# A change to a kernel

A Trainium2 kernel in raw Bass. Each change is traced through the code before it is run; then its result is given, and at the end why.

## The inputs

From the reference program:

~~~python
kernel_name = 'mk_recurrent_d1_jaxref_r8_3e0b0f'
~~~

The reference program's inputs, by name, type and shape:

~~~text
L0_attn_x: float32 [8, 512, 128]
L0_attn_Wq: float32 [128, 128]
L0_attn_Wk: float32 [128, 128]
L0_attn_Wv: float32 [128, 128]
L0_attn_Wo: float32 [128, 128]
L0_attn_compressibility: float32 [16, 1, 1]
L0_attn_phase_threshold: float32 [16, 1, 1]
L0_ffn_norm1_w: float32 [128]
L0_ffn_norm2_w: float32 [128]
L0_ffn_wq: float32 [128, 128]
L0_ffn_wk: float32 [128, 128]
L0_ffn_wv: float32 [128, 128]
L0_ffn_wo: float32 [128, 128]
L0_ffn_router_w: float32 [128, 8]
L0_ffn_sh_gate: float32 [128, 256]
L0_ffn_sh_up: float32 [128, 256]
L0_ffn_sh_down: float32 [256, 128]
L0_ffn_e_gate: float32 [8, 128, 256]
L0_ffn_e_up: float32 [8, 128, 256]
L0_ffn_e_down: float32 [8, 256, 128]
~~~

## The kernel

This version passes the check below. Parts that the changes do not touch are left out, as marked.

~~~python
import concourse.bass as bass
from concourse import mybir
from contextlib import ExitStack
B, L, D = 8, 512, 128
H, HD = 16, 8
E, F = 8, 256
NE = E + 1
NT = L // 128
NG = H // 4
VW = 12
NFH = F // 128
PAIRS = [(0, 0), (0, 1), (0, 2), (1, 0), (1, 1), (2, 0)]
HP = H // 2
HALF = 64
ROW_ADD = HD * len(PAIRS)
RUNS = {"X": (0, 4), "Y": (4, 6), "F": (4, 6), "Z": (6, 8)}
MASKED = -10000.0
NEVER = -1e30
STAGE1 = [(g, "all", [j]) for g in range(NG) for j in range(NT)]
STAGE2 = [(g, kind, js) for g in range(NG) for kind, js in (("first", [0]), ("second", [1]), ("rest", [3, 2]))]
ATTENTION = STAGE1 + STAGE2
N1, UNITS = len(STAGE1), len(ATTENTION)
SLOTS = 4
def width(n):
    _g, kind, js = ATTENTION[n]
    return L if kind == "all" else sum(L - 128 * j for j in js)
MAX = {run: [("first" if run == "F" else "max", 2 * hp + r, t) for hp in range(*pairs) for t in range(NT) for r in range(2)] for run, pairs in RUNS.items()}
EXPERT, END = UNITS, UNITS + NE
PLACES = {n: [] for n in range(END + 1)}
def spread(work, counts):
    at = 0
    for n, count in counts.items():
        PLACES[n] += work[at:at + count]
        at += count
    assert at == len(work)
spread(MAX["F"], {0: 1, 1: 4, 2: 4, 3: 4, 4: 3})
spread(MAX["Z"], {1: 1, 2: 2, 3: 2, 4: 2, 5: 2, 6: 3, 7: 2, 8: 2})
PLACES[5].insert(0, "maxT_F")
PLACES[9] += ["maxT_Z"]
PLACES[16] += ["xnT", "hT"]
PLACES[17] += ["Q2"]
# ... lines 42 to 50 left out
PLACES[EXPERT] += ["suffix"]
PLACES[EXPERT + 1] += [("oT1", 0), "combT", ("oT1", 1)]
PLACES[EXPERT + 3] += [("oT1", 2), ("oT1", 3)]
spread(MAX["X"], {EXPERT + e: n for e, n in enumerate((0, 4, 6, 6, 6, 6, 4))})
spread(MAX["Y"], {EXPERT + 6: 2, EXPERT + 7: 7, EXPERT + 8: 7})
PLACES[EXPERT + 4].insert(2, "V1")
PLACES[EXPERT + 4].insert(4, "ctxT1")
PLACES[EXPERT + 5].insert(2, "proj1")
PLACES[EXPERT + 7].insert(2, "maxT_X")
PLACES[END - 1] += ["maxT_Y"]
PLACES[END] += ["outT"]
AHEAD = {"xnT", "hT", "Q2", "K2", "V2", "Q1", "K1", "V1", "maxT_X", "maxT_Y", *MAX["X"], *MAX["Y"]}
FIRST_ROW = {"maxT_F", *MAX["F"]}
class Uses:
    def __init__(self, own, following, before=(0, 0), first=False):
        done = set() if own else {"maxT_Y", *MAX["Y"]}
        self.places = {n: [w for w in work if (first if w in FIRST_ROW else following if w in AHEAD else own) and w not in done]
                       for n, work in PLACES.items()}
        self.order = [w for n in sorted(self.places) for w in self.places[n]]
        self.at = {name: n for n, name in enumerate(self.order)}
        self.total = [(len(self.order) + 1) // 2, len(self.order) // 2]
        self.before = before
# ... lines 73 to 75 left out
    def row(self, it):
        later = Uses.__new__(Uses)
        later.places, later.order, later.at, later.total = self.places, self.order, self.at, self.total
        later.before = tuple(b + it * t for b, t in zip(self.before, self.total))
        return later
FIRST = Uses(False, True)
ROW0 = Uses(True, True, FIRST.total, True)
LOOP = Uses(True, True, tuple(f + r for f, r in zip(FIRST.total, ROW0.total)))
ROWS = [ROW0] + [LOOP.row(it - 1) for it in range(1, B - 1)] + [Uses(True, False, LOOP.row(B - 2).before)]
S_USES = UNITS + NE
O_USES = (2 * NG // 2 + 1, 2 * NG // 2)
WEIGHED = 2 * len(STAGE2)
DOWNS = NE + 1
DEPTH = 3
SPLIT_STEPS = 8
def program(nc, x, par, n1w, n2w, w1, w2, router, w_gu, w_dn, out):
# ... lines 92 to 94 left out
    with ctx_:
        def sb(name, shape, t=fp32):
            return ctx_.enter_context(nc.sbuf_tensor(name, shape, t))
        def sem(name):
            return ctx_.enter_context(nc.semaphore(name))
        xin = sb("xin", [128, NT, D])
        xres = sb("xres", [128, NT, D])
# ... lines 102 to 107 left out
        xnT = sb("xnT", [128, L])
        hT = sb("hT", [128, L])
# ... lines 110 to 112 left out
        sT = sb("sT", [128, L])
        gT = h2T
        corr = h2T[:, :].rearrange("p (t d) -> p t d", t=NT)
        split = [sb(f"split{i}", [128, L]) for i in range(2)]
        parts = [sb(f"parts{i}", [128, 3, L], bf16) for i in range(2)]
        stack = {n: sb("stack" + n, [128, HP, L], bf16) for n in ("Q2", "K2", "Q1", "K1")}
        KX = sb("KX", [128, 2, RUNS["Y"][1], L], bf16)
        V2 = sb("V2", [128, NT, H, VW])
        V1 = sb("V1", [128, NT, H, VW])
        PT = sb("PT", [128, SLOTS, 4 * L])
        AB = [PT[:, i, 0:NFH * L] for i in range(DEPTH)]
        CB = sb("CB", [128, E, L])
        OS = sb("OS", [128, NG, L])
# ... lines 126 to 132 left out
        n1s = sb("n1s", [128, 1])
# ... lines 134 to 141 left out
        mh = {run: sb("mh" + run, [128, 2, n], bf16) for run, n in count.items()}
# ... lines 143 to 146 left out
        rinv = sb("rinv", [128, 3, NT])
        newton = sb("newton", [128, 2, NT])
        ssum = sb("ssum", [128, NT])
        rden = sb("rden", [128, NT, H])
        dsum = sb("dsum", [128, NT, H])
        dcorr = sb("dcorr", [128, NT, H])
        cneg = sb("cneg", [128, H])
# ... lines 154 to 177 left out
        scratch = {n: nc.dram_tensor("scr" + n, [3, 128, L], bf16).ap() for n in stack}
        weights_of = nc.dram_tensor("scrC", [E, L], fp32).ap()
        def pb(name, cols):
            return ctx_.enter_context(nc.psum_tensor(name, [128, cols], fp32))
        S = [pb("S0", 1024), pb("S1", 1024)]
        O = [pb("O0", 512), pb("O1", 512)]
        M = [pb("M0", 512), pb("M1", 512)]
        s_full, s_read = [sem("s_full0"), sem("s_full1")], [sem("s_read0"), sem("s_read1")]
        m_full, m_read = [sem("m_full0"), sem("m_full1")], [sem("m_read0"), sem("m_read1")]
        o_read = [sem("o_read0"), sem("o_read1")]
# ... lines 188 to 192 left out
        down_done = sem("down_done")
# ... lines 194 to 196 left out
        parts_ready, prod_ready = sem("parts_ready"), sem("prod_ready")
        max_ready = {run: sem("max_ready" + run) for run in RUNS}
# ... lines 199 to 201 left out
        row_in = {run: sem("row_in" + run) for run in RUNS}
        xin_in, xres_in, written = sem("xin_in"), sem("xres_in"), sem("written")
# ... lines 204 to 206 left out
        dve_step, pool_step = sem("dve_step"), sem("pool_step")
        passed = sem("passed")
        carried = sem("carried")
        gated = sem("gated")
        cleared, shaped, counted, kset, setup, tau_step = (
            sem(n) for n in ("cleared", "shaped", "counted", "kset", "setup", "tau_step"))
        x_t = x.rearrange("b (t p) d -> b p t d", p=128)
        out_t = out.rearrange("b (t p) d -> b p t d", p=128)
        block = ctx_.enter_context(nc.Block())
        def full(u, name):
            k, n = u(name)
            return m_full[k], n + 1
        def read(u, name):
            k, n = u(name)
            return m_read[k], n + 2
# ... lines 222 to 224 left out
        def wait_apart(engine, semaphore, value):
            engine.wait_ge(semaphore, value)
            engine.sem_inc(passed, 1)
# ... lines 228 to 232 left out
        def _(sp):
# ... lines 234 to 238 left out
            def restack(names, first, bt):
                for i, name in enumerate(names):
                    sp.wait_ge(parts_ready, bt * 4 + first + i + 1)
                    sp.dma_start(scratch[name].rearrange("a p n -> p a n"), parts[(first + i) % 2][:, :, :]).then_inc(stored[name], 16)
                for name in names:
                    side = 0 if name[0] == "Q" else 1
                    sp.wait_ge(stored[name], bt * 16 + 16)
                    if name == "K2":
                        for r in range(2):
                            for c, pair in enumerate(PAIRS):
                                sp.dma_start(KX[HALF * r + HD * c:HALF * r + HD * c + HD, r, :, :],
                                             scratch[name][pair[1]].rearrange("(h r d) n -> r d h n", r=2, d=HD)[r][:, 0:RUNS["Y"][1], :])\
                                    .then_inc(stacked_KX, 16)
                    for r in range(2):
                        for c, pair in enumerate(PAIRS):
                            sp.dma_start(stack[name][HALF * r + HD * c:HALF * r + HD * c + HD, :, :],
                                         scratch[name][pair[side]].rearrange("(h r d) n -> r d h n", r=2, d=HD)[r])\
                                .then_inc(stacked[name], 16)
            def maxima_rows(run):
                per, (p0, p1) = count[run] // 2, RUNS[run]
                for part in range(2):
                    for r in range(2):
                        at, i = HALF * r + ROW_ADD + part, 2 * part + r
                        sp.dma_start(stack["Q2"][at:at + 1, p0:p1, :].rearrange("o h (t n) -> o (h t) n", n=128),
                                     mT[run][i * per:(i + 1) * per, :]).then_inc(row_in[run], 16)
            def prepare(u, bt, it=None):
                if it is None:
                    restack(("Q2", "K2"), 0, bt)
                    sp.wait_ge(setup, 2)
                    restack(("Q1", "K1"), 2, bt)
                else:
                    for k in range(2):
                        wait_apart(sp, s_full[k], it * S_USES + N1)
                    restack(("Q2",), 0, bt)
                    restack(("K2",), 1, bt)
                    for k in range(2):
                        wait_apart(sp, s_full[k], it * S_USES + UNITS)
                    spread_weights(u, it)
                    restack(("Q1",), 2, bt)
                    restack(("K1",), 3, bt)
                for run in ("X",) if it is None else ("X", "Y"):
                    wait_apart(sp, *read(u, "maxT_" + run))
                    maxima_rows(run)
            def spread_weights(u, it):
                wait_apart(sp, *read(u, "combT"))
                sp.dma_start(weights_of, cT[:, :]).then_inc(cb_stored, 16)
                wait_apart(sp, cb_stored, it * 16 + 16)
                for e in range(E):
                    sp.dma_start(CB[:, e, :], weights_of[e:e + 1, :].broadcast_to([128, L])).then_inc(cb_full[e], 16)
            def row(u, it, following):
                if following:
                    wait_apart(sp, h_ready, it + 1)
                    sp.dma_start(xin[:, :, :], x_t[bass.ds(it + 1, 1)].rearrange("o p t d -> (o p) t d")).then_inc(xin_in, 16)
                sp.dma_start(xres[:, :, :], x_t[bass.ds(it, 1)].rearrange("o p t d -> (o p) t d")).then_inc(xres_in, 16)
                for run in ("F", "Z") if it == 0 else ("Z",):
                    wait_apart(sp, *read(u, "maxT_" + run))
                    maxima_rows(run)
                if following:
                    prepare(u, it + 1, it)
                else:
                    spread_weights(u, it)
                wait_apart(sp, *read(u, "outT"))
                sp.dma_start(out_t[bass.ds(it, 1)].rearrange("o p t d -> (o p) t d"), xres[:, :, :]).then_inc(written, 16)
                wait_apart(sp, written, it * 16 + 16)
            sp.wait_ge(kset, 3)
            prepare(FIRST, 0)
            for it in range(B):
# ... lines 306 to 345 left out
            def row(u, it, following):
                wait_apart(pool, xn_ready, it + 1)
                wait_apart(pool, down_done, it * DOWNS + DEPTH)
                g.tensor_scalar(x1[:, :, :], xn[:, :, :], 1.0, None, ALU.mult).then_inc(carried, 1)
                for n in range(N1, UNITS):
                    if following and n == 18:
                        steps = split_steps(u, "Q2", it + 1, True)
                    if following and n == 21:
                        steps = split_steps(u, "K2", it + 1, True)
                    if following and 18 <= n < 24:
                        next(steps)
                for e in range(1, NE - 1):
                    if following and e < 3:
                        for _step in split_steps(u, ("Q1", "K1")[e - 1], it + 1, True):
                            pass
                    weigh_expert(it, e)
# ... lines 362 to 372 left out
        def _(act):
# ... lines 374 to 386 left out
            def evacuate(u, name, dst, **scale):
                k, _n = u(name)
                act.wait_ge(*full(u, name))
                a.activation(dst, M[k][0:dst.shape[0], 0:dst.shape[-1]], ACT.Identity, **scale).then_inc(m_read[k], 1)
# ... lines 391 to 406 left out
            def take(u, name, bt):
                if name[:5] == "maxT_":
                    evacuate(u, name, mT[name[5]][:, :])
                elif name == "xnT":
                    evacuate(u, name, xnT[:, :])
                elif name == "hT":
                    evacuate(u, name, hT[:, :], scale=n1s[:, :])
                elif name == "h2T":
                    k, _n = u(name)
                    act.wait_ge(*full(u, name))
                    a.activation(h2T[:, :], M[k][:, :], ACT.Identity, scale=n2s[:, :])
                    a.activation(h2hi[:, :], M[k][:, :], ACT.Identity, scale=n2s[:, :]).then_inc(m_read[k], 1)
                elif name in ("ctxT2", "ctxT1"):
                    evacuate(u, name, ctxT[:, :])
                elif name == "proj1":
                    evacuate(u, name, sT[:, :])
                elif name in ("V2", "V1"):
                    copy_v(u, name, V2 if name == "V2" else V1)
                elif name in ("Q2", "K2", "Q1", "K1"):
                    projection(u, name, bt)
# ... lines 427 to 431 left out
            def weights(it, n, q):
                w = width(n)
                if q == 0:
                    act.wait_ge(pv_done, it * UNITS + n + 1)
                if q == 0 and n in (0, 2):
                    act.wait_ge(down_done, it * DOWNS + n + 1)
                k, c = score_use(it, 2 * n + q)
                act.wait_ge(s_full[k], c + 1)
                a.activation(PT[:, n % SLOTS, 2 * q * w:2 * q * w + 2 * w].rearrange("p (r n) -> p r n", r=2),
                             S[k][:, :].rearrange("p (r n) -> p r n", r=2)[:, :, 0:w],
                             ACT.Exp if n < N1 else ACT.Sigmoid).then_inc(s_read[k], 1)
            def row(u, it, following):
                bt = it + 1
                outs = {**{NT * G + NT + (2 if G < NG - 1 else 1): G for G in range(NG)}, **{N1 + 3 * g + 6: NG + g for g in range(NG - 2)},
                        UNITS - 1: 2 * NG - 2}
                for n in range(UNITS):
                    names = u.places[n]
                    weights(it, n, 0)
                    for name in names[:len(names) // 2]:
                        take(u, name, bt)
                    weights(it, n, 1)
                    if n == N1 + 6:
                        act.wait_ge(*full(u, ("oT2", NT - 1)))
                    if n in outs:
                        acc_out(it, outs[n])
                    for name in names[len(names) // 2:]:
                        take(u, name, bt)
                    if n == 24:
                        act.wait_ge(*read(u, "proj2"))
                        for t in range(NT):
                            a.activation(h2t[:, t, :], x1[:, t, :], ACT.Square, accum_out=ssum[:, t:t + 1]).then_inc(squared, 1)
                act.wait_ge(*read(u, "logits"))
                a.activation(lp[:, :, :], ld[:, :, :], ACT.Sigmoid).then_inc(exps_ready, 1)
                a.activation(lq[:, :, :], ld[:, :, :], ACT.Sigmoid, scale=-1.0).then_inc(exps_ready, 1)
                for e in range(NE):
                    k, c = score_use(it, 2 * (EXPERT + e))
                    act.wait_ge(s_full[k], c + 1)
                    act.wait_ge(down_done, it * DOWNS + e + 1)
                    if e < DEPTH:
                        act.wait_ge(pv_done, it * UNITS + UNITS + e + 1)
                    a.activation(AB[e % DEPTH], S[k][:, :], ACT.Silu).then_inc(s_read[k], 1)
                    if e == 0:
                        acc_out(it, 2 * NG - 1)
                    for name in u.places[EXPERT + e]:
                        take(u, name, bt)
                    if e == 0:
                        act.wait_ge(gap_ready, it + 1)
                        a.activation(wgap[:, :], dtop[:, :], ACT.Tanh, scale=0.5).then_inc(top_ready, 1)
                act.wait_ge(down_done, it * DOWNS + DOWNS + DEPTH)
                a.activation(gT[:, :], O[0][:, :], ACT.Silu).then_inc(o_read[0], 1)
            tau()
            act.wait_ge(n_in, 32)
            for n in FIRST.places:
# ... lines 485 to 493 left out
                        act.wait_ge(gu_in, 32)
                        for i in range(2):
                            a.activation(wgu_hi[:, :, i * F:i * F + F], gu_raw[i], ACT.Copy).then_inc(gu_hi, 1)
            for it in range(B):
                row(ROWS[it], it, it < B - 1)
        @block.vector
        def _(dve):
# ... lines 501 to 533 left out
            def maximum(u, name):
                _m, h, t = name
                k, _n = u(name)
                dve.wait_ge(*full(u, name))
                v.tensor_reduce(nmax[:, h % 2, h // 2, t:t + 1], M[k][:, :], AX.X, ALU.max, negate=True).then_inc(m_read[k], 1)
            def maxima_parts(u, run):
                blocks, dst, ready = MAX[run], mh[run], max_ready[run]
                for b in blocks[-2:]:
                    dve.wait_ge(*read(u, b))
                p0, p1 = RUNS[run]
                src = nmax[:, :, p0:p1, :].rearrange("p r h t -> p r (h t)")
                hi, lo = (dst[:, part, :].rearrange("p (r n) -> p r n", r=2) for part in range(2))
                step(v.tensor_copy(hi, src))
                v.tensor_tensor(lo, src, hi, ALU.subtract).then_inc(ready, 1)
# ... lines 548 to 595 left out
                v.tensor_tensor(comb[:, :, :], lp[:, :, :], lq[:, :, :], ALU.add).then_inc(comb_ready, 1)
            def take(u, it, name):
                k, _n = u(name)
                if name[0] in ("max", "first"):
                    maximum(u, name)
                elif name[0] in ("oT1", "oT2"):
                    if name == ("oT1", 0):
                        dve.wait_ge(*read(u, "suffix"))
                    attention_out(u, *name)
                elif name == "proj2":
                    dve.wait_ge(*full(u, name))
                    dve.wait_ge(carried, it + 1)
                    v.tensor_tensor(x1[:, :, :].rearrange("p t d -> p (t d)"), M[k][:, :],
                                    x1[:, :, :].rearrange("p t d -> p (t d)"), ALU.add).then_inc(m_read[k], 1)
                elif name == "logits":
                    dve.wait_ge(*full(u, name))
                    lg = M[k][:, 0:NT * E].rearrange("p (t e) -> p t e", t=NT)
                    step(v.tensor_reduce(lmax[:, :], lg, AX.X, ALU.max))
                    v.tensor_tensor(ld[:, :, :], lg, lmax[:, :].unsqueeze(2).broadcast_to([128, NT, E]),
                                    ALU.subtract).then_inc(m_read[k], 1)
                    router(u, it)
                elif name == "suffix":
                    dve.wait_ge(*full(u, name))
                    v.tensor_tensor(corr[:, :, :].rearrange("p t (h d) -> p t h d", h=H),
                                    M[k][:, :].rearrange("p (t h d) -> p t h d", t=NT, h=H),
                                    cneg[:, :].unsqueeze(1).unsqueeze(3).broadcast_to([128, NT, H, HD]),
                                    ALU.mult).then_inc(m_read[k], 1)
                elif name == "combT":
                    dve.wait_ge(*full(u, name))
                    v.tensor_copy(cT[:, :], M[k][0:E, :]).then_inc(m_read[k], 1)
            last_of = {run: max(n for n, names in PLACES.items() if MAX[run][-1] in names) for run in ("X", "Y")}
            def row(u, it, following):
                bt = it + 1
                for n in range(N1):
                    for name in u.places[n]:
                        take(u, it, name)
                    if n == 4 and it == 0:
                        maxima_parts(u, "F")
                    if n == 8:
                        maxima_parts(u, "Z")
                if following:
# ... lines 637 to 655 left out
                take(u, it, "logits")
                for e in range(NE):
                    work = u.places[EXPERT + e]
                    early = len(work) * 4 // 6 if e > 1 else len(work) * 3 // 4
                    if e > 0:
                        for name in work[:early]:
                            take(u, it, name)
# ... lines 663 to 678 left out
                v.tensor_tensor(AB[(NE - 1) % DEPTH].rearrange("p (f n) -> p f n", f=NFH),
                                AB[(NE - 1) % DEPTH].rearrange("p (f n) -> p f n", f=NFH),
                                CB[:, E - 1, :].unsqueeze(1).broadcast_to([128, NFH, L]), ALU.mult).then_inc(routed_last, 1)
                dve.wait_ge(o_read[0], it * O_USES[0] + O_USES[0] + 1)
                dve.wait_ge(*read(u, "proj1"))
                v.tensor_tensor(gT[:, :], gT[:, :], sT[:, :], ALU.mult).then_inc(prod_ready, 1)
                k, _n = u("outT")
                dve.wait_ge(*full(u, "outT"))
                dve.wait_ge(xres_in, it * 16 + 16)
                v.tensor_tensor(xres[:, :, :].rearrange("p t d -> p (t d)"), M[k][:, :],
                                xres[:, :, :].rearrange("p t d -> p (t d)"), ALU.add).then_inc(m_read[k], 1)
            for k in range(2):
                dve.sem_inc(m_read[k], 1)
                dve.sem_inc(s_read[k], 1)
# ... lines 693 to 725 left out
            v.tensor_copy(stack["Q1"][:, :, :], brow[:, :].unsqueeze(2).broadcast_to([128, HP, L])).then_inc(setup, 1)
# ... lines 727 to 734 left out
            v.tensor_scalar(never[:, :], below[:, :], NEVER, None, ALU.mult)
            step(v.tensor_copy(identb[:, :], ident[:, :]))
            dve.sem_inc(down_done, DEPTH)
            for name in MAX["X"]:
                maximum(FIRST, name)
            maxima_parts(FIRST, "X")
            for it in range(B):
                row(ROWS[it], it, it < B - 1)
        @block.tensor
        def _(pe):
            t_ = nc.tensor
            order, current = [], [None]
            def begin(u, name):
                order.append(name)
                assert u.order[len(order) - 1] == name, (name, u.order[len(order) - 1])
                k, _n = u(name)
                pe.wait_ge(*free(u, name))
                return k
# ... lines 753 to 765 left out
            def maximum(u, name):
                k = begin(u, name)
                _m, h, t = name
                a, hp = HALF * (h % 2), h // 2
                if name in MAX["X"] or name in MAX["Y"]:
                    t_.matmul(M[k][:, :], stack["Q2"][:, hp, t * 128:t * 128 + 128], KX[:, h % 2, hp, :],
                              start=True, stop=True).then_inc(m_full[k], 1)
                    return
                t_.matmul(M[k][:, :], stack["Q2"][a:a + ROW_ADD, hp, t * 128:t * 128 + 128], stack["K2"][a:a + ROW_ADD, hp, :],
                          start=True, stop=True).then_inc(m_full[k], 1)
            def maxima_T(u, name, src, ready, n):
                pe.wait_ge(ready, n + 1)
                k = begin(u, name)
                t_.matmul(M[k][0:src.shape[1] * src.shape[2], 0:128], src[:, :, :], identb[:, :], start=True, stop=True)\
                    .then_inc(m_full[k], 1)
# ... lines 781 to 785 left out
            def scores(it, n, q):
                k, c = score_use(it, 2 * n + q)
                pe.wait_ge(s_read[k], c + 1)
                g, _kind, js = ATTENTION[n]
                key, query = ("K2", "Q2") if n < N1 else ("K1", "Q1")
                hp, at = 2 * g + q, 0
                if n >= N1:
                    for j in js:
                        for r in range(2):
                            t_.matmul(S[k][:, 512 * r + at:512 * r + at + 128], identb[:, :], never[:, :],
                                      start=(j == js[0]), stop=False, skip_group_check=True)
                        at += L - 128 * j
                    at = 0
                for j in js:
                    i0 = 0 if n < N1 else 128 * j
                    for r in range(2):
                        rows = slice(HALF * r, HALF * r + HALF)
                        last = t_.matmul(S[k][:, 512 * r + at:512 * r + at + L - i0],
                                         stack[key][rows, hp, 128 * j:128 * j + 128],
                                         stack[query][rows, hp, i0:L], start=n < N1, stop=True, skip_group_check=n >= N1)
                    at += L - i0
                last.then_inc(s_full[k], 1)
            def with_v(it, n, half=None):
                g, _kind, js = ATTENTION[n]
                G, V, w = (g, V2, width(n)) if n < N1 else (NG + g, V1, width(n))
                k, c = acc_use(it, G)
                if js[0] == 0:
                    pe.wait_ge(o_read[k], c + 1)
                if n >= N1:
                    pe.wait_ge(weighed, it * WEIGHED + 2 * (n - N1) + 2)
                elif half != 1:
                    for i in range(2):
                        pe.wait_ge(s_read[i], it * S_USES + n + 2)
                at = 0
                for j in js:
                    i0, i1 = (128 * j if n >= N1 else 0, L) if half is None else (half * L // 2, (half + 1) * L // 2)
                    if n < N1:
                        at = i0
                    for q in range(4):
                        last = t_.matmul(O[k][32 * q:32 * q + VW, i0:i1], V[:, j, 4 * g + q, :],
                                         PT[:, n % SLOTS, w * q + at:w * q + at + i1 - i0],
                                         start=(j == 0), stop=(NT - 1 in js and j == js[-1] and half != 0))
                    at += i1 - i0
                if half != 0:
                    last.then_inc(pv_done, 1)
            def second_product(it, e):
                if e == 0:
                    pe.wait_ge(o_read[0], it * O_USES[0] + NG + 1)
                    k, c = score_use(it, 2 * EXPERT + 1)
                    pe.wait_ge(s_read[k], c + 2)
                else:
                    pe.wait_ge(*((routed, it * (E - 1) + e) if e < NE - 1 else (routed_last, it + 1)))
                for f in range(NFH):
                    last = t_.matmul(O[0][:, :], wdn[:, e, f, :], AB[e % DEPTH][:, f * 512:f * 512 + 512],
                                     start=(e == 0 and f == 0), stop=(e == NE - 1 and f == NFH - 1))
                    if f == 0:
                        yield
                last.then_inc(down_done, 1)
                yield
# ... lines 845 to 861 left out
                    pe.wait_ge(*read(u, earlier))
            def work(u, it, name):
                bt = it + 1
                if name[0] in ("max", "first"):
                    if name == MAX["X"][0]:
                        for done in (stacked["Q2"], stacked_KX):
                            pe.wait_ge(done, (bt + 1) * 32 * len(PAIRS))
                    maximum(u, name)
                elif name[:5] == "maxT_":
                    run = name[5]
                    maxima_T(u, name, mh[run], max_ready[run], bt if run == "X" else it)
                elif name == "xnT":
                    pe.wait_ge(xn_ready, bt + 1)
                    transposed(u, name, xn)
# ... lines 876 to 926 left out
                    for t in range(NT):
                        last = t_.matmul(M[k][0:E, t * 128:t * 128 + 128], comb[:, t, :], ident[:, :], start=True, stop=True)
                    last.then_inc(m_full[k], 1)
                elif name == "outT":
                    pe.wait_ge(prod_ready, it + 1)
                    k = begin(u, name)
                    for t in range(NT):
                        last = t_.transpose(M[k][:, t * 128:t * 128 + 128], gT[:, t * 128:t * 128 + 128], ident[:, :])
                    last.then_inc(m_full[k], 1)
            def first_scores(it):
                pe.wait_ge(stacked["K2"], (it + 1) * 32 * len(PAIRS))
                pe.wait_ge(row_in["X"], (it + 1) * 64)
                for q in range(2):
                    scores(it, 0, q)
            def row(u, it, following):
                order.clear()
                current[0] = u
                v_at = {n: n - 2 for n in range(2, N1 + 2)} | {n: n - 3 for n in range(N1 + 3, UNITS)}
                for n in range(UNITS):
                    if n == N1 - 1:
                        pe.wait_ge(setup, 2)
                    for run, (p0, _p1) in RUNS.items():
                        if n == NT * (p0 // 2) and n and not (run == "Y" and it == 0 or run == "F" and it > 0):
                            pe.wait_ge(row_in[run], (it if run == "Y" else it + 1) * 64)
                    if n == N1:
                        for name in ("Q1", "K1"):
                            pe.wait_ge(stacked[name], (it + 1) * 32 * len(PAIRS))
                    names = u.places[n]
                    for i in range(4):
                        if i % 2 == 0:
                            if n:
                                scores(it, n, i // 2)
                        elif v_at.get(n, N1) < N1 and v_at[n] % NT > 0:
                            with_v(it, v_at[n], i // 2)
                        elif n in v_at and i == 1:
# ... lines 962 to 971 left out
                            with_v(it, UNITS - 2 + i)
                        for name in names[len(names) * i // steps:len(names) * (i + 1) // steps]:
                            work(u, it, name)
                for _step in second_product(it, NE - 2):
                    pass
                for t in range(NT):
                    last = t_.matmul(O[0][:, t * 128:t * 128 + 128], x1[:, t, :], ident[:, :], start=False, stop=False)
                last.then_inc(down_done, 1)
                for _step in second_product(it, NE - 1):
                    pass
                if following:
                    first_scores(it + 1)
                work(u, it, "outT")
                assert order == u.order
            pe.wait_ge(shaped, 4)
            for n in FIRST.places:
                for name in FIRST.places[n]:
                    work(FIRST, -1, name)
            pe.wait_ge(dn_in, 16)
            pe.wait_ge(pv_done, SLOTS)
            first_scores(0)
            for it in range(B):
                row(ROWS[it], it, it < B - 1)
_INS = ["x", "par", "n1w", "n2w", "w1", "w2", "router", "w_gu", "w_dn"]
def kernel(L0_attn_x, L0_attn_Wq, L0_attn_Wk, L0_attn_Wv, L0_attn_Wo, L0_attn_compressibility, L0_attn_phase_threshold,
# ... lines 997 to 1021 left out
    args = [nc.dram_tensor("in_" + n, arrays[n].shape, mb.dt.from_np(arrays[n].dtype), kind="ExternalInput").ap() for n in _INS]
    out = nc.dram_tensor("out_0", (B, L, D), mb.dt.float32, kind="ExternalOutput").ap()
# ... lines 1024 to 1027 left out
~~~

## The check

Each version is built for the chip and then run in the instruction-level simulator with its race detector on. The run must end, and the outputs must be finite and agree with the reference within bounds. A version can fail by a data race, a semaphore race, a deadlock, NaN or inf, wrong values, a read of memory that it has not written, or a refusal by the build. The simulator fills memory that was never written with NaN and refuses most reads of bytes that still belong to an earlier tile.

## Change 1, to the kernel above

~~~diff
--- before.py
+++ after.py
@@ -13,7 +13,8 @@
 HP = H // 2
 HALF = 64
 ROW_ADD = HD * len(PAIRS)
-RUNS = {"X": (0, 4), "Y": (4, 6), "F": (4, 6), "Z": (6, 8)}
+RUNS = {"X": (0, 2), "W": (2, 4), "Y": (4, 6), "Z": (6, 8)}
+PADDED = 4
 MASKED = -10000.0
 NEVER = -1e30
 STAGE1 = [(g, "all", [j]) for g in range(NG) for j in range(NT)]
@@ -24,7 +25,7 @@
 def width(n):
     _g, kind, js = ATTENTION[n]
     return L if kind == "all" else sum(L - 128 * j for j in js)
-MAX = {run: [("first" if run == "F" else "max", 2 * hp + r, t) for hp in range(*pairs) for t in range(NT) for r in range(2)] for run, pairs in RUNS.items()}
+MAX = {run: [("max", 2 * hp + r, t) for hp in range(*pairs) for t in range(NT) for r in range(2)] for run, pairs in RUNS.items()}
 EXPERT, END = UNITS, UNITS + NE
 PLACES = {n: [] for n in range(END + 1)}
 def spread(work, counts):
@@ -33,9 +34,10 @@
         PLACES[n] += work[at:at + count]
         at += count
     assert at == len(work)
-spread(MAX["F"], {0: 1, 1: 4, 2: 4, 3: 4, 4: 3})
-spread(MAX["Z"], {1: 1, 2: 2, 3: 2, 4: 2, 5: 2, 6: 3, 7: 2, 8: 2})
-PLACES[5].insert(0, "maxT_F")
+spread(MAX["Y"], {0: 1, 1: 3, 2: 4, 3: 4, 4: 4})
+spread(MAX["Z"], {5: 3, 6: 4, 7: 4, 8: 5})
+PLACES[3].insert(2, "outT")
+PLACES[5].insert(2, "maxT_Y")
 PLACES[9] += ["maxT_Z"]
 PLACES[16] += ["xnT", "hT"]
 PLACES[17] += ["Q2"]
@@ -51,21 +53,18 @@
 PLACES[EXPERT] += ["suffix"]
 PLACES[EXPERT + 1] += [("oT1", 0), "combT", ("oT1", 1)]
 PLACES[EXPERT + 3] += [("oT1", 2), ("oT1", 3)]
-spread(MAX["X"], {EXPERT + e: n for e, n in enumerate((0, 4, 6, 6, 6, 6, 4))})
-spread(MAX["Y"], {EXPERT + 6: 2, EXPERT + 7: 7, EXPERT + 8: 7})
+spread(MAX["X"], {EXPERT + e: n for e, n in enumerate((0, 0, 5, 4, 4, 3))})
+spread(MAX["W"], {EXPERT + 5 + e: n for e, n in enumerate((2, 6, 6, 2))})
 PLACES[EXPERT + 4].insert(2, "V1")
 PLACES[EXPERT + 4].insert(4, "ctxT1")
 PLACES[EXPERT + 5].insert(2, "proj1")
-PLACES[EXPERT + 7].insert(2, "maxT_X")
-PLACES[END - 1] += ["maxT_Y"]
-PLACES[END] += ["outT"]
-AHEAD = {"xnT", "hT", "Q2", "K2", "V2", "Q1", "K1", "V1", "maxT_X", "maxT_Y", *MAX["X"], *MAX["Y"]}
-FIRST_ROW = {"maxT_F", *MAX["F"]}
+PLACES[EXPERT + 6].insert(2, "maxT_X")
+PLACES[END] += ["maxT_W", "outL"]
+AHEAD = {"xnT", "hT", "Q2", "K2", "V2", "Q1", "K1", "V1", "maxT_X", *MAX["X"], "maxT_W", *MAX["W"]}
 class Uses:
-    def __init__(self, own, following, before=(0, 0), first=False):
-        done = set() if own else {"maxT_Y", *MAX["Y"]}
-        self.places = {n: [w for w in work if (first if w in FIRST_ROW else following if w in AHEAD else own) and w not in done]
-                       for n, work in PLACES.items()}
+    def __init__(self, own, following, before=(0, 0), behind=True):
+        here = {"outT": own and behind, "outL": own and not following}
+        self.places = {n: [w for w in work if here.get(w, following if w in AHEAD else own)] for n, work in PLACES.items()}
         self.order = [w for n in sorted(self.places) for w in self.places[n]]
         self.at = {name: n for n, name in enumerate(self.order)}
         self.total = [(len(self.order) + 1) // 2, len(self.order) // 2]
@@ -79,7 +78,7 @@
         later.before = tuple(b + it * t for b, t in zip(self.before, self.total))
         return later
 FIRST = Uses(False, True)
-ROW0 = Uses(True, True, FIRST.total, True)
+ROW0 = Uses(True, True, FIRST.total, behind=False)
 LOOP = Uses(True, True, tuple(f + r for f, r in zip(FIRST.total, ROW0.total)))
 ROWS = [ROW0] + [LOOP.row(it - 1) for it in range(1, B - 1)] + [Uses(True, False, LOOP.row(B - 2).before)]
 S_USES = UNITS + NE
@@ -116,7 +115,7 @@
         split = [sb(f"split{i}", [128, L]) for i in range(2)]
         parts = [sb(f"parts{i}", [128, 3, L], bf16) for i in range(2)]
         stack = {n: sb("stack" + n, [128, HP, L], bf16) for n in ("Q2", "K2", "Q1", "K1")}
-        KX = sb("KX", [128, 2, RUNS["Y"][1], L], bf16)
+        KX = sb("KX", [128, 2, PADDED, L], bf16)
         V2 = sb("V2", [128, NT, H, VW])
         V1 = sb("V1", [128, NT, H, VW])
         PT = sb("PT", [128, SLOTS, 4 * L])
@@ -147,6 +146,7 @@
         rinv = sb("rinv", [128, 3, NT])
         newton = sb("newton", [128, 2, NT])
         ssum = sb("ssum", [128, NT])
+        warm = sb("warm", [128, 1])
         rden = sb("rden", [128, NT, H])
         dsum = sb("dsum", [128, NT, H])
         dcorr = sb("dcorr", [128, NT, H])
@@ -207,6 +207,7 @@
         dve_step, pool_step = sem("dve_step"), sem("pool_step")
         passed = sem("passed")
         carried = sem("carried")
+        out_scaled = sem("out_scaled")
         gated = sem("gated")
         cleared, shaped, counted, kset, setup, tau_step = (
             sem(n) for n in ("cleared", "shaped", "counted", "kset", "setup", "tau_step"))
@@ -247,7 +248,7 @@
                         for r in range(2):
                             for c, pair in enumerate(PAIRS):
                                 sp.dma_start(KX[HALF * r + HD * c:HALF * r + HD * c + HD, r, :, :],
-                                             scratch[name][pair[1]].rearrange("(h r d) n -> r d h n", r=2, d=HD)[r][:, 0:RUNS["Y"][1], :])\
+                                             scratch[name][pair[1]].rearrange("(h r d) n -> r d h n", r=2, d=HD)[r][:, 0:PADDED, :])\
                                     .then_inc(stacked_KX, 16)
                     for r in range(2):
                         for c, pair in enumerate(PAIRS):
@@ -276,7 +277,7 @@
                     spread_weights(u, it)
                     restack(("Q1",), 2, bt)
                     restack(("K1",), 3, bt)
-                for run in ("X",) if it is None else ("X", "Y"):
+                for run in ("X", "W"):
                     wait_apart(sp, *read(u, "maxT_" + run))
                     maxima_rows(run)
             def spread_weights(u, it):
@@ -285,21 +286,25 @@
                 wait_apart(sp, cb_stored, it * 16 + 16)
                 for e in range(E):
                     sp.dma_start(CB[:, e, :], weights_of[e:e + 1, :].broadcast_to([128, L])).then_inc(cb_full[e], 16)
+            def store(u, it, name):
+                wait_apart(sp, *read(u, name))
+                sp.dma_start(out_t[bass.ds(it, 1)].rearrange("o p t d -> (o p) t d"), xres[:, :, :]).then_inc(written, 16)
+                wait_apart(sp, written, it * 16 + 16)
             def row(u, it, following):
                 if following:
                     wait_apart(sp, h_ready, it + 1)
                     sp.dma_start(xin[:, :, :], x_t[bass.ds(it + 1, 1)].rearrange("o p t d -> (o p) t d")).then_inc(xin_in, 16)
+                if it > 0:
+                    store(u, it - 1, "outT")
                 sp.dma_start(xres[:, :, :], x_t[bass.ds(it, 1)].rearrange("o p t d -> (o p) t d")).then_inc(xres_in, 16)
-                for run in ("F", "Z") if it == 0 else ("Z",):
+                for run in ("Y", "Z"):
                     wait_apart(sp, *read(u, "maxT_" + run))
                     maxima_rows(run)
                 if following:
                     prepare(u, it + 1, it)
                 else:
                     spread_weights(u, it)
-                wait_apart(sp, *read(u, "outT"))
-                sp.dma_start(out_t[bass.ds(it, 1)].rearrange("o p t d -> (o p) t d"), xres[:, :, :]).then_inc(written, 16)
-                wait_apart(sp, written, it * 16 + 16)
+                    store(u, it, "outL")
             sp.wait_ge(kset, 3)
             prepare(FIRST, 0)
             for it in range(B):
@@ -419,7 +424,7 @@
                 elif name in ("ctxT2", "ctxT1"):
                     evacuate(u, name, ctxT[:, :])
                 elif name == "proj1":
-                    evacuate(u, name, sT[:, :])
+                    evacuate(u, name, sT[:, :], scale=0.5)
                 elif name in ("V2", "V1"):
                     copy_v(u, name, V2 if name == "V2" else V1)
                 elif name in ("Q2", "K2", "Q1", "K1"):
@@ -433,8 +438,9 @@
                 w = width(n)
                 if q == 0:
                     act.wait_ge(pv_done, it * UNITS + n + 1)
-                if q == 0 and n in (0, 2):
-                    act.wait_ge(down_done, it * DOWNS + n + 1)
+                done = {0: 0, 1: 1, 2: DEPTH}
+                if q == 0 and n in done and it * DOWNS + done[n] > 0:
+                    act.wait_ge(down_done, it * DOWNS + done[n])
                 k, c = score_use(it, 2 * n + q)
                 act.wait_ge(s_full[k], c + 1)
                 a.activation(PT[:, n % SLOTS, 2 * q * w:2 * q * w + 2 * w].rearrange("p (r n) -> p r n", r=2),
@@ -444,7 +450,7 @@
                 bt = it + 1
                 outs = {**{NT * G + NT + (2 if G < NG - 1 else 1): G for G in range(NG)}, **{N1 + 3 * g + 6: NG + g for g in range(NG - 2)},
                         UNITS - 1: 2 * NG - 2}
-                for n in range(UNITS):
+                for n in range(2, UNITS):
                     names = u.places[n]
                     weights(it, n, 0)
                     for name in names[:len(names) // 2]:
@@ -477,8 +483,15 @@
                     if e == 0:
                         act.wait_ge(gap_ready, it + 1)
                         a.activation(wgap[:, :], dtop[:, :], ACT.Tanh, scale=0.5).then_inc(top_ready, 1)
+                if following:
+                    a.activation(warm[:, :], n1s[:, :], ACT.Exp)
+                    for q in range(2):
+                        weights(it + 1, 0, q)
+                    take(u, "maxT_W", bt)
+                    for q in range(2):
+                        weights(it + 1, 1, q)
                 act.wait_ge(down_done, it * DOWNS + DOWNS + DEPTH)
-                a.activation(gT[:, :], O[0][:, :], ACT.Silu).then_inc(o_read[0], 1)
+                a.activation(gT[:, :], O[0][:, :], ACT.Tanh, scale=0.5).then_inc(o_read[0], 1)
             tau()
             act.wait_ge(n_in, 32)
             for n in FIRST.places:
@@ -494,6 +507,9 @@
                         act.wait_ge(gu_in, 32)
                         for i in range(2):
                             a.activation(wgu_hi[:, :, i * F:i * F + F], gu_raw[i], ACT.Copy).then_inc(gu_hi, 1)
+            for n in range(2):
+                for q in range(2):
+                    weights(0, n, q)
             for it in range(B):
                 row(ROWS[it], it, it < B - 1)
         @block.vector
@@ -596,7 +612,7 @@
                 v.tensor_tensor(comb[:, :, :], lp[:, :, :], lq[:, :, :], ALU.add).then_inc(comb_ready, 1)
             def take(u, it, name):
                 k, _n = u(name)
-                if name[0] in ("max", "first"):
+                if name[0] == "max":
                     maximum(u, name)
                 elif name[0] in ("oT1", "oT2"):
                     if name == ("oT1", 0):
@@ -620,17 +636,34 @@
                                     M[k][:, :].rearrange("p (t h d) -> p t h d", t=NT, h=H),
                                     cneg[:, :].unsqueeze(1).unsqueeze(3).broadcast_to([128, NT, H, HD]),
                                     ALU.mult).then_inc(m_read[k], 1)
+                elif name in ("outT", "outL"):
+                    dve.wait_ge(*full(u, name))
+                    dve.wait_ge(xres_in, it * 16)
+                    v.tensor_tensor(xres[:, :, :].rearrange("p t d -> p (t d)"), M[k][:, :],
+                                    xres[:, :, :].rearrange("p t d -> p (t d)"), ALU.add).then_inc(m_read[k], 1)
                 elif name == "combT":
                     dve.wait_ge(*full(u, name))
                     v.tensor_copy(cT[:, :], M[k][0:E, :]).then_inc(m_read[k], 1)
-            last_of = {run: max(n for n, names in PLACES.items() if MAX[run][-1] in names) for run in ("X", "Y")}
+            def out_by_s(it):
+                dve.wait_ge(down_done, (it + 1) * DOWNS + DEPTH)
+                dve.wait_ge(*read(ROWS[it], "proj1"))
+                v.tensor_tensor(sT[:, :], sT[:, :], O[0][:, :], ALU.mult).then_inc(out_scaled, 1)
+            def out_gated(it):
+                dve.wait_ge(o_read[0], (it + 1) * O_USES[0] + 1)
+                dve.wait_ge(out_scaled, it + 1)
+                v.scalar_tensor_tensor(gT[:, :], gT[:, :], 1.0, sT[:, :], ALU.add, ALU.mult).then_inc(prod_ready, 1)
+            last_of = {run: max(n for n, names in PLACES.items() if MAX[run][-1] in names) for run in ("X", "W")}
             def row(u, it, following):
                 bt = it + 1
                 for n in range(N1):
                     for name in u.places[n]:
                         take(u, it, name)
-                    if n == 4 and it == 0:
-                        maxima_parts(u, "F")
+                    if n == 0 and it > 0:
+                        out_by_s(it - 1)
+                    if n == 1 and it > 0:
+                        out_gated(it - 1)
+                    if n == 4:
+                        maxima_parts(u, "Y")
                     if n == 8:
                         maxima_parts(u, "Z")
                 if following:
@@ -656,7 +689,7 @@
                 take(u, it, "logits")
                 for e in range(NE):
                     work = u.places[EXPERT + e]
-                    early = len(work) * 4 // 6 if e > 1 else len(work) * 3 // 4
+                    early = len(work) * 4 // 6 if e > 1 else 2
                     if e > 0:
                         for name in work[:early]:
                             take(u, it, name)
@@ -679,14 +712,10 @@
                 v.tensor_tensor(AB[(NE - 1) % DEPTH].rearrange("p (f n) -> p f n", f=NFH),
                                 AB[(NE - 1) % DEPTH].rearrange("p (f n) -> p f n", f=NFH),
                                 CB[:, E - 1, :].unsqueeze(1).broadcast_to([128, NFH, L]), ALU.mult).then_inc(routed_last, 1)
-                dve.wait_ge(o_read[0], it * O_USES[0] + O_USES[0] + 1)
-                dve.wait_ge(*read(u, "proj1"))
-                v.tensor_tensor(gT[:, :], gT[:, :], sT[:, :], ALU.mult).then_inc(prod_ready, 1)
-                k, _n = u("outT")
-                dve.wait_ge(*full(u, "outT"))
-                dve.wait_ge(xres_in, it * 16 + 16)
-                v.tensor_tensor(xres[:, :, :].rearrange("p t d -> p (t d)"), M[k][:, :],
-                                xres[:, :, :].rearrange("p t d -> p (t d)"), ALU.add).then_inc(m_read[k], 1)
+                if not following:
+                    out_by_s(it)
+                    out_gated(it)
+                    take(u, it + 1, "outL")
             for k in range(2):
                 dve.sem_inc(m_read[k], 1)
                 dve.sem_inc(s_read[k], 1)
@@ -735,9 +764,10 @@
             v.tensor_scalar(never[:, :], below[:, :], NEVER, None, ALU.mult)
             step(v.tensor_copy(identb[:, :], ident[:, :]))
             dve.sem_inc(down_done, DEPTH)
-            for name in MAX["X"]:
-                maximum(FIRST, name)
-            maxima_parts(FIRST, "X")
+            for run in ("X", "W"):
+                for name in MAX[run]:
+                    maximum(FIRST, name)
+                maxima_parts(FIRST, run)
             for it in range(B):
                 row(ROWS[it], it, it < B - 1)
         @block.tensor
@@ -745,6 +775,10 @@
             t_ = nc.tensor
             order, current = [], [None]
             def begin(u, name):
+                if u is not current[0]:
+                    assert current[0] is None or order == current[0].order
+                    order.clear()
+                    current[0] = u
                 order.append(name)
                 assert u.order[len(order) - 1] == name, (name, u.order[len(order) - 1])
                 k, _n = u(name)
@@ -767,7 +801,7 @@
                 k = begin(u, name)
                 _m, h, t = name
                 a, hp = HALF * (h % 2), h // 2
-                if name in MAX["X"] or name in MAX["Y"]:
+                if name in MAX["X"] or name in MAX["W"]:
                     t_.matmul(M[k][:, :], stack["Q2"][:, hp, t * 128:t * 128 + 128], KX[:, h % 2, hp, :],
                               start=True, stop=True).then_inc(m_full[k], 1)
                     return
@@ -811,6 +845,8 @@
                 k, c = acc_use(it, G)
                 if js[0] == 0:
                     pe.wait_ge(o_read[k], c + 1)
+                if n == 0 and half != 1 and it > 0:
+                    pe.wait_ge(out_scaled, it)
                 if n >= N1:
                     pe.wait_ge(weighed, it * WEIGHED + 2 * (n - N1) + 2)
                 elif half != 1:
@@ -862,14 +898,14 @@
                     pe.wait_ge(*read(u, earlier))
             def work(u, it, name):
                 bt = it + 1
-                if name[0] in ("max", "first"):
+                if name[0] == "max":
                     if name == MAX["X"][0]:
                         for done in (stacked["Q2"], stacked_KX):
                             pe.wait_ge(done, (bt + 1) * 32 * len(PAIRS))
                     maximum(u, name)
                 elif name[:5] == "maxT_":
                     run = name[5]
-                    maxima_T(u, name, mh[run], max_ready[run], bt if run == "X" else it)
+                    maxima_T(u, name, mh[run], max_ready[run], bt if run in ("X", "W") else it)
                 elif name == "xnT":
                     pe.wait_ge(xn_ready, bt + 1)
                     transposed(u, name, xn)
@@ -927,8 +963,8 @@
                     for t in range(NT):
                         last = t_.matmul(M[k][0:E, t * 128:t * 128 + 128], comb[:, t, :], ident[:, :], start=True, stop=True)
                     last.then_inc(m_full[k], 1)
-                elif name == "outT":
-                    pe.wait_ge(prod_ready, it + 1)
+                elif name in ("outT", "outL"):
+                    pe.wait_ge(prod_ready, it if name == "outT" else it + 1)
                     k = begin(u, name)
                     for t in range(NT):
                         last = t_.transpose(M[k][:, t * 128:t * 128 + 128], gT[:, t * 128:t * 128 + 128], ident[:, :])
@@ -939,23 +975,22 @@
                 for q in range(2):
                     scores(it, 0, q)
             def row(u, it, following):
-                order.clear()
-                current[0] = u
                 v_at = {n: n - 2 for n in range(2, N1 + 2)} | {n: n - 3 for n in range(N1 + 3, UNITS)}
-                for n in range(UNITS):
+                for name in u.places[1]:
+                    work(u, it, name)
+                for n in range(2, UNITS):
                     if n == N1 - 1:
                         pe.wait_ge(setup, 2)
                     for run, (p0, _p1) in RUNS.items():
-                        if n == NT * (p0 // 2) and n and not (run == "Y" and it == 0 or run == "F" and it > 0):
-                            pe.wait_ge(row_in[run], (it if run == "Y" else it + 1) * 64)
+                        if n == NT * (p0 // 2) and n:
+                            pe.wait_ge(row_in[run], (it + 1) * 64)
                     if n == N1:
                         for name in ("Q1", "K1"):
                             pe.wait_ge(stacked[name], (it + 1) * 32 * len(PAIRS))
                     names = u.places[n]
                     for i in range(4):
                         if i % 2 == 0:
-                            if n:
-                                scores(it, n, i // 2)
+                            scores(it, n, i // 2)
                         elif v_at.get(n, N1) < N1 and v_at[n] % NT > 0:
                             with_v(it, v_at[n], i // 2)
                         elif n in v_at and i == 1:
@@ -972,17 +1007,24 @@
                             with_v(it, UNITS - 2 + i)
                         for name in names[len(names) * i // steps:len(names) * (i + 1) // steps]:
                             work(u, it, name)
+                if following:
+                    first_scores(it + 1)
                 for _step in second_product(it, NE - 2):
                     pass
+                if following:
+                    work(u, it, "maxT_W")
+                    for q in range(2):
+                        scores(it + 1, 1, q)
+                    for name in ROWS[it + 1].places[0]:
+                        work(ROWS[it + 1], it + 1, name)
                 for t in range(NT):
                     last = t_.matmul(O[0][:, t * 128:t * 128 + 128], x1[:, t, :], ident[:, :], start=False, stop=False)
                 last.then_inc(down_done, 1)
                 for _step in second_product(it, NE - 1):
                     pass
-                if following:
-                    first_scores(it + 1)
-                work(u, it, "outT")
-                assert order == u.order
+                if not following:
+                    work(u, it, "outL")
+                    assert order == u.order
             pe.wait_ge(shaped, 4)
             for n in FIRST.places:
                 for name in FIRST.places[n]:
@@ -990,6 +1032,10 @@
             pe.wait_ge(dn_in, 16)
             pe.wait_ge(pv_done, SLOTS)
             first_scores(0)
+            for q in range(2):
+                scores(0, 1, q)
+            for name in ROWS[0].places[0]:
+                work(ROWS[0], 0, name)
             for it in range(B):
                 row(ROWS[it], it, it < B - 1)
 _INS = ["x", "par", "n1w", "n2w", "w1", "w2", "router", "w_gu", "w_dn"]
~~~

### Trace

1. The diff, hunk by hunk.
 - RUNS becomes X(0,2), W(2,4), Y(4,6), Z(6,8), and PADDED=4. F and "first" go.
 - PLACES: Y in 0..4, Z in 5..8, outT at 3, maxT_Y at 5, X in EXPERT+2..+5, W in EXPERT+5..+8, maxT_X at +6, maxT_W and outL at END.
 - Uses gets `behind`. KX shrinks to 4 pairs. New SBUF `warm`, new semaphore `out_scaled`.
 - SP: `store`; the previous row's output is stored in the next row; W rows go through `prepare`.
 - ACT: proj1 scaled by 0.5; new down_done thresholds; units 0 and 1 of the next row pulled ahead; Tanh replaces Silu.
 - DVE: `out_by_s` reads O[0], then `out_gated`; outT/outL taken; `early` is 2 for e<=1.
 - PE: the order check moves into `begin`; first scores, maxT_W, unit 1 and places[0] move to the row tail; one wait on out_scaled.

2. Spread counts. Each run has 2 pairs × 4 × 2 = 16 blocks. Y is 1+3+4+4+4=16, Z is 3+4+4+5=16, X is 5+4+4+3=16 and W is 2+6+6+2=16. `assert at == len(work)` holds for all four. DVE calls `maxima_parts(u, "Y")` after place 4 and Z after place 8, exactly where each run ends.

3. Are the max rows present before the scores? The PE waits `row_in[run]` at n=NT*(p0//2): W at 4, Y at 8, Z at 12, value (it+1)*64. SP issues four DMAs of 16 per run per row. W of row 0 comes from `prepare(FIRST, 0)`; W of row 3 comes from row 2's prepare, total 256 = 4*64. Y and Z of row it are issued in SP's row it. X is waited in first_scores. All counts agree.

4. KX holds pairs 0..3, and the padded matmul is used only for X and W. Its DMA source slice 0:4 matches [8,4,512]. Y now uses rows a:a+48 of stack Q2 and K2. Its first block, places[0], follows first_scores, which waits stacked["K2"]; stacked["Q2"] was waited at the first X block. The next restack waits for s_full at it*37+16, behind every Y and Z matmul in PE order.

5. Do the early units overwrite AB? AB[0..2] are the heads of PT slots 0..2. down_done starts at 3 and gains 10 a row. Expert 6 (AB[0]) ends at it*10+10, and unit 0 of the next row waits (it+1)*10+0. Expert 7 (AB[1]) ends at it*10+11, and unit 1 waits that value. Expert 8 ends at it*10+13, and unit 2 waits (it+1)*10+3. In row 0 unit 0 omits the wait, but its `s_full` depends on row_in X, hence on DVE maxima issued after `dve.sem_inc(down_done, DEPTH)`. No overlap.

6. Does the new tail deadlock? The PE, after its expert loop, issues first_scores(it+1). These need s_read of expert 8's score uses. ACT's Silu of expert 8 waits only it*10+9, experts 0..5. Then comes second_product(7), then maxT_W, which waits max_ready["W"]. The DVE lines around last_of are left out; last_of["W"] is EXPERT+8, whose matmuls are already issued. ACT performs unit 0 (needs expert 6), takes maxT_W, then performs unit 1 (needs expert 7 and scores(it+1,1)). The PE issues each before depending on ACT for it. SP supplies row_in X before it waits on maxT_W. The order is acyclic.

7. M-bank order: `begin` asserts that the old row's order is complete when the Uses object changes. For a following row, END contains only maxT_W; then ROWS[it+1].places[0] is one Y block. Places[1] opens the next PE row. DVE takes places 0, 1, 2 in that order. ACT skips places 0 and 1, which hold only max blocks. If maxT_W and the next Y block share a bank through odd length, ACT can still read maxT_W without that Y block.

8. Output values: sT=0.5*p, then sT*=O, then gT=(tanh(O/2)+1)*sT. That equals O*sigmoid(O)*p, the former Silu product. `scalar_tensor_tensor` has SBUF operands starting in one quadrant. `out_by_s` has one PSUM input. Both are legal.

9. Lifetime of gT, which is h2T: it now survives to outT at place 3. ACT rewrites h2T only after m_full of h2T, which the PE issues after outT. sT is rewritten at the next proj1, behind outT and its prod_ready. Row it's outT waits prod_ready at it; row 7's outL waits 8. DVE supplies one per row.

10. xres: in row 3, SP stores row 2 after outT is read, waits written=48, then loads row 3. DVE's outT in row 3 waits xres_in at 48, the three prior loads; the fourth cannot start before this add. In row 7, outL waits 128, eight loads. Row 0 drops outT by behind=False, and SP guards with it > 0. This closes.

11. O[0] reuse: DVE reads it in `out_by_s` and ACT in the Tanh. The next writer, with_v(it+1,0), waits `o_read[k]` and `pe.wait_ge(out_scaled, it)`. For it=1 that requires out_scaled 1, from out_by_s(0) at DVE n=0. Neither reader depends on that write. Write-after-read is closed.

12. Are the two reads of O[0] ordered against each other? ACT waits down_done at it*10+13; DVE waits (it+1)*10+3, the same number, plus proj1. Nothing orders them. The Trainium skill's PSUM page says that even ScalarE-read with VectorE-read on one bank and quadrant raises PSUM_COLLISION on silicon. As memory accesses, two reads do not conflict in bytes, and whether the check counts read against read is not shown. This suspicion stays open.

13. `early`=2: at e=1 the list [oT1 0, combT, oT1 1] gives 3*3//4=2, so nothing is lost. At e=0 the printed early loop is skipped, and the rest is left out (lines 663-678), so nothing can be charged there.

14. `warm` is written from n1s, which ACT waited for by n_in, and is never read. Space: KX loses 4 KiB per partition, `warm` is tiny. The mh and mT counts come from left-out lines keyed by run. mT["W"] is rewritten at the tail, after row_in["W"] was waited at n=4 and passed on through later s_full.

15. Weighing: semaphore values, slots, order and arithmetic all close. The riskiest new access is DVE's read of O[0]; against the next write it is closed by `pe.wait_ge(out_scaled, it)`. The only residue is the unordered ACT and DVE reads of one bank, which would appear as a bank conflict if the check counts reads. The forecast is a pass, with that reservation.

Verdict before the run: it passes the check (chance of passing: 70 in 100).

### Result

The version failed with a data race.

~~~text
PsumBankConflict: PSUM bank conflict (core 0): DVE READ(O0) and the earlier Activation READ(O0) both use PSUM bank 4, partitions 0-31, and nothing orders them: the earlier instruction is Activation instruction #132 and engine DVE is only synchronized with Activation instructions through #128.
Prior Instruction I-1874 : ACT Activation wait:S[down_done]>=13 out=[dt.float32@h2T_set:[[512, 128], [1, 512]]] in=[dt.float32@O0_set:[[512, 128], [1, 512]], 0, 0.5, 0] func=ActivationFunctionType.Tanh  update:S[o_read0]++1
Current Instruction I-4138 : DVE TensorTensor wait:S[m_read0]>=59 out=[dt.float32@sT_set:[[512, 128], [1, 512]]] in=[dt.float32@sT_set:[[512, 128], [1, 512]], dt.float32@O0_set:[[512, 128], [1, 512]]] op=AluOpType.mult  update:S[out_scaled]++1
~~~

## Trying a fix

Step 12 names it. DVE #I-4138, `out_by_s`, and Activation #I-1874, the `Tanh` behind `down_done` 13, read bank 4; DVE knows Activation only through #128, not #132. Waiting in `out_by_s` for the `Tanh`'s own `o_read[0]` count supplies the order, before `out_scaled` frees the bank.

~~~diff
--- before.py
+++ after.py
@@ -646,5 +646,5 @@
                     v.tensor_copy(cT[:, :], M[k][0:E, :]).then_inc(m_read[k], 1)
             def out_by_s(it):
-                dve.wait_ge(down_done, (it + 1) * DOWNS + DEPTH)
+                dve.wait_ge(o_read[0], (it + 1) * O_USES[0] + 1)
                 dve.wait_ge(*read(ROWS[it], "proj1"))
                 v.tensor_tensor(sT[:, :], sT[:, :], O[0][:, :], ALU.mult).then_inc(out_scaled, 1)
~~~

The `Tanh` itself raises `o_read[0]` to (it + 1) * 5 + 1 after its `down_done` wait, so DVE's read follows both it and the last product. The `Tanh` needs units 0 and 1 and `maxT_W`, none behind `out_by_s`, so no cycle appears. The next write still waits `out_scaled`. No space or count changes. The remaining risk is a later fault that this one hid, perhaps around left-out lines. Chance of passing: 77 in 100.

The patched version passed the check.

The pass confirms that the wait on `o_read[0]` orders DVE's read behind the `Tanh`; the patched version was not run on a chip. The patch cures the fault. It gives up the overlap of the `sT` product with the `Tanh`, and the DVE work behind `out_by_s` is held as well. The same `o_read[0]` wait in `out_gated` is now redundant, and needs no mending. No printed line shows a second such pair.

## Why change 1 failed

The rule that decides is in the Trainium skill's page on PSUM: two engines on one bank and quadrant collide, reads against reads included. Before the change, ACT alone read the final O[0]. DVE multiplied gT by sT, both in SBUF, after its `o_read[0]` wait, so it did not touch the bank there.

On a chip, reads that overlap in time raise PSUM_COLLISION (status 1004) and mostly return wrong data; no chip run of this kernel is shown.

The trace in hindsight. Step 12 found the exact pair and even wrote "Nothing orders them", then left it open with "whether the check counts read against read is not shown". That was the error. The check's list of failures does not name a bank conflict, but the result files it under data races. Its line that "two reads do not conflict in bytes" is true but settles nothing, since the rule that the step had just cited goes by bank × quadrant. The equal thresholds that the step itself wrote down were enough to forecast a failure.

Step 11 closes the reads against the next writer, which is sound but a different pair; the patched version still relies on it. Step 15 then says that "order" closes, which is false for this pair, and treats the pair as a residue, although it should have ranked first. The recounts in steps 2, 3, 5 and 10 hold. The trace named no second fault, and the passing run shows none.

To carry over. When a change gives a second engine a read of a PSUM bank and quadrant, look for an order from one reader to the other, by one semaphore or a chain of them, not only from each reader to the next writer: two waits on the same producer count order neither.
